# A change to a kernel

A Trainium2 kernel in Tile for eight cores. Each change is traced through the code before it is run; then its result is given, and at the end why.

## The inputs

From the reference program:

~~~python
kernel_name = 'mk_vit_tower_d1_tok_img256_r4_34f72c'
~~~

The reference program's inputs, by name, type and shape, before any split over the cores:

~~~text
x: bfloat16 [16, 1, 128, 512]
L0_tok_W: bfloat16 [64, 64]
L0_tok_b: bfloat16 [64]
L0_tok_pos_embed: bfloat16 [1, 1024, 64]
L0_attn_Wk: bfloat16 [64, 64]
L0_attn_bk: bfloat16 [64]
L0_attn_Wq: bfloat16 [64, 64]
L0_attn_bq: bfloat16 [64]
L0_attn_Wv: bfloat16 [64, 64]
L0_attn_bv: bfloat16 [64]
L0_attn_Wr: bfloat16 [64, 64]
L0_attn_br: bfloat16 [64]
L0_ffn_gate_w: bfloat16 [64, 16]
L0_ffn_gate_b: bfloat16 [16]
L0_ffn_w1: bfloat16 [16, 64, 128]
L0_ffn_w2: bfloat16 [16, 64, 128]
L0_ffn_w3: bfloat16 [16, 128, 64]
~~~

## The kernel

This version passes the check below.

~~~python
from concourse import mybir, bass
BF = mybir.dt.bfloat16
F32 = mybir.dt.float32
ALU = mybir.AluOpType
ACT = mybir.ActivationFunctionType
AX = mybir.AxisListType
EPS = 1e-5
def input_shard_spec():
    return {"x": (("core_a", "core_b", "hbm"), None, None, None)}
def kernel(tc, ins, outs):
    nc = tc.nc
    out = outs[0]
    from contextlib import ExitStack
    with ExitStack() as st:
        cp = st.enter_context(tc.tile_pool(name="const", bufs=1))
        wp = st.enter_context(tc.tile_pool(name="work", bufs=1))
        rp = st.enter_context(tc.tile_pool(name="rot", bufs=3))
        hp = st.enter_context(tc.tile_pool(name="hps", bufs=1, space=bass.MemoryType.PSUM))
        ps = st.enter_context(tc.tile_pool(name="ps", bufs=6, space=bass.MemoryType.PSUM))
        def bank(dt=F32):
            return ps.tile([128, 512 if dt == F32 else 1024], dt, tag="b", name="b")
        nc.scalar.preload_act_table_set("natural_log_exp_and_others")
        X = cp.tile([128, 8, 128], BF, name="X")
        xs = ins["x"].rearrange("i o (m r) (q f) -> (i o m) q r f", r=8, q=4)
        wst = cp.tile([64, 5, 64], BF, name="wst")
        rows = cp.tile([1, 3, 64], BF, name="rows")
        cols = cp.tile([128, 2], BF, name="cols")
        pos = cp.tile([64, 1024], BF, name="pos")
        gw = cp.tile([128, 16], BF, name="gw")
        w1 = cp.tile([128, 16, 128], BF, name="w1")
        w2 = cp.tile([128, 16, 128], BF, name="w2")
        w3 = cp.tile([128, 16, 64], BF, name="w3")
        nc.sync.dma_start(out=X[0:128:4, :, :], in_=xs[:, 0, :, :])
        nc.scalar.dma_start(out=X[1:128:4, :, :], in_=xs[:, 1, :, :])
        nc.gpsimd.dma_start(out=wst[:, 0, :], in_=ins["L0_tok_W"][:, :])
        nc.sync.dma_start(out=X[2:128:4, :, :], in_=xs[:, 2, :, :])
        nc.scalar.dma_start(out=X[3:128:4, :, :], in_=xs[:, 3, :, :])
        nc.sync.dma_start(out=pos[:], in_=ins["L0_tok_pos_embed"].rearrange("o (c j) e -> (o c) (j e)", j=16))
        nc.sync.dma_start(out=rows[:, 0, :], in_=ins["L0_tok_b"][None, :])
        nc.sync.dma_start(out=wst[:, 1, :], in_=ins["L0_attn_Wk"][:, :])
        nc.sync.dma_start(out=wst[:, 2, :], in_=ins["L0_attn_Wq"][:, :])
        nc.sync.dma_start(out=wst[:, 3, :], in_=ins["L0_attn_Wv"][:, :])
        nc.sync.dma_start(out=rows[:, 1, :], in_=ins["L0_attn_bq"][None, :])
        nc.sync.dma_start(out=cols[0:64, 0:1], in_=ins["L0_attn_bq"][:, None])
        nc.sync.dma_start(out=cols[64:128, 0:1], in_=ins["L0_attn_bq"][:, None])
        nc.sync.dma_start(out=wst[:, 4, :], in_=ins["L0_attn_Wr"][:, :])
        nc.sync.dma_start(out=cols[0:64, 1:2], in_=ins["L0_attn_bv"][:, None])
        nc.sync.dma_start(out=rows[:, 2, :], in_=ins["L0_attn_br"][None, :])
        gb = cp.tile([1, 16], BF, name="gb")
        nc.sync.dma_start(out=gb[:], in_=ins["L0_ffn_gate_b"][None, :])
        nc.sync.dma_start(out=gw[0:64, :], in_=ins["L0_ffn_gate_w"][:, :])
        nc.sync.dma_start(out=gw[64:128, :], in_=ins["L0_ffn_gate_w"][:, :])
        for t, n in ((w1, "L0_ffn_w1"), (w2, "L0_ffn_w2")):
            sw = ins[n].rearrange("e d h -> d e h")
            nc.sync.dma_start(out=t[0:64], in_=sw)
            nc.sync.dma_start(out=t[64:128], in_=sw)
        nc.sync.dma_start(out=w3[:], in_=ins["L0_ffn_w3"].rearrange("e h o -> h e o"))
        epst = cp.tile([128, 1], F32, name="epst")
        nc.vector.memset(epst[:], EPS)
        idf = cp.tile([128, 128], F32, name="idf")
        nc.gpsimd.memset(idf[:], 1.0)
        nc.gpsimd.affine_select(out=idf[:], in_=idf[:], compare_op=ALU.is_equal, fill=0.0, base=0,
                                pattern=[[-1, 128]], channel_multiplier=1)
        idb = cp.tile([128, 128], BF, name="idb")
        nc.gpsimd.tensor_copy(idb[:], idf[:])
        ones = cp.tile([128, 128], BF, name="ones")
        nc.gpsimd.memset(ones[:], 1.0)
        id2 = cp.tile([64, 2, 64], BF, name="id2")
        nc.gpsimd.tensor_copy(id2[:], idb[0:64, 0:64][:, None, :].to_broadcast([64, 2, 64]))
        mask = cp.tile([128, 16, 8], BF, name="mask")
        nc.gpsimd.memset(mask[:], 1.0)
        nc.gpsimd.affine_select(out=mask[:], in_=mask[:], compare_op=ALU.is_ge, fill=0.0, base=0,
                                pattern=[[-8, 16], [0, 8]], channel_multiplier=1)
        nc.gpsimd.affine_select(out=mask[:], in_=mask[:], compare_op=ALU.is_ge, fill=0.0, base=7,
                                pattern=[[8, 16], [0, 8]], channel_multiplier=-1)
        maskf = mask[:].rearrange("p a b -> p (a b)")
        sel = cp.tile([128, 8, 128], BF, name="sel")
        nc.gpsimd.memset(sel[:], 1.0)
        nc.gpsimd.affine_select(out=sel[:], in_=sel[:], compare_op=ALU.is_ge, fill=0.0, base=7,
                                pattern=[[-128, 8], [-1, 128]], channel_multiplier=8)
        nc.gpsimd.affine_select(out=sel[:], in_=sel[:], compare_op=ALU.is_ge, fill=0.0, base=0,
                                pattern=[[128, 8], [1, 128]], channel_multiplier=-8)
        bqc = cp.tile([128, 1], F32, name="bqc")
        nc.gpsimd.tensor_copy(bqc[:], cols[:, 0:1])
        gwf = cp.tile([128, 16], F32, name="gwf")
        nc.gpsimd.tensor_copy(gwf[:], gw[:])
        wst2 = cp.tile([64, 5, 2, 64], BF, name="wst2")
        bd = cp.tile([128, 4, 128], BF, name="bd")
        nc.vector.memset(bd[:], 0.0)
        wrT = cp.tile([128, 64], BF, name="wrT")
        def prep(lo, hi):
            nc.vector.tensor_copy(wst2[:, lo:hi], wst[:, lo:hi, None, :].to_broadcast([64, hi - lo, 2, 64]))
            wps = bank(BF)
            for i in range(lo, hi):
                nc.tensor.transpose(wps[:, i * 64:(i + 1) * 64],
                                    wst2[:, i, :, :].rearrange("p a b -> p (a b)"), idb[0:64, 0:64])
            wv = wps[:, 0:320].rearrange("p (i o) -> p i o", o=64)
            m = min(hi, 4)
            nc.vector.tensor_copy(bd[0:64, lo:m, 0:64], wv[0:64, lo:m, :])
            nc.vector.tensor_copy(bd[64:128, lo:m, 64:128], wv[64:128, lo:m, :])
            if hi == 5:
                nc.vector.tensor_copy(wrT[:], wv[:, 4, :])
        prep(0, 1)
        h = [hp.tile([128, 8, 64], F32, name=f"h{i}") for i in range(2)]
        for i in range(2):
            nc.tensor.matmul(h[i][:], id2[:].rearrange("p a b -> p (a b)"), pos[:, i * 512:(i + 1) * 512], start=True, stop=False,
                             skip_group_check=True)
            nc.tensor.matmul(h[i][:], ones[0:1, :], rows[:, 0:1, :].to_broadcast([1, 8, 64]),
                             start=False, stop=False, skip_group_check=True)
        XT = wp.tile([128, 8, 128], BF, name="XT")
        Xr = wp.tile([128, 16, 8, 8], BF, name="Xr")
        xv = X[:].rearrange("p r (j c) -> p j r c", c=8)
        nc.vector.tensor_copy(Xr[:, 0:8], xv[:, 0:8])
        nc.scalar.copy(Xr[:, 8:16], xv[:, 8:16])
        xps = bank(BF)
        for j2 in range(8):
            nc.tensor.transpose(xps[:, j2 * 128:(j2 + 1) * 128], Xr[:, 2 * j2:2 * j2 + 2].rearrange("p j r c -> p (j r c)"), idb[:])
        for i in range(2):
            eng = nc.vector.tensor_copy if i == 0 else nc.scalar.copy
            eng(XT[:, 4 * i:4 * i + 4, :].rearrange("p a b -> p (a b)"), xps[:, i * 512:(i + 1) * 512])
        for j2 in range(8):
            nc.tensor.matmul(h[j2 // 4][:, 2 * (j2 % 4):2 * (j2 % 4) + 2, :], XT[:, j2, :], bd[:, 0, :],
                             start=False, stop=False, skip_group_check=True)
        prep(1, 5)
        def layernorm(i, dst):
            src = h[i][:]
            sq = rp.tile([128, 8, 64], F32, name="sq")
            nc.scalar.activation(sq[:], src, ACT.Square)
            s = rp.tile([128, 8], F32, name="s")
            nc.vector.tensor_reduce(s[:], src, AX.X, ALU.add)
            m = rp.tile([128, 8], F32, name="m")
            nc.vector.tensor_scalar(m[:], s[:], 1.0 / 64, None, op0=ALU.mult)
            xc = rp.tile([128, 8, 64], F32, name="xc")
            nc.vector.tensor_tensor(xc[:], src, m[:][:, :, None].to_broadcast([128, 8, 64]), ALU.subtract)
            ss = rp.tile([128, 8], F32, name="ss")
            nc.vector.tensor_reduce(ss[:], sq[:], AX.X, ALU.add)
            m2 = rp.tile([128, 8], F32, name="m2")
            nc.vector.tensor_tensor(m2[:], m[:], m[:], ALU.mult)
            v = rp.tile([128, 8], F32, name="v")
            nc.vector.scalar_tensor_tensor(v[:], ss[:], 1.0 / 64, m2[:], ALU.mult, ALU.subtract)
            lnv = rp.tile([128, 8], F32, name="lnv")
            nc.scalar.activation(lnv[:], v[:], ACT.Ln, bias=epst[:])
            r = rp.tile([128, 8], F32, name="r")
            nc.scalar.activation(r[:], lnv[:], ACT.Exp, scale=-0.5)
            nc.vector.tensor_tensor(dst, xc[:], r[:][:, :, None].to_broadcast([128, 8, 64]), ALU.mult)
        xn = wp.tile([128, 16, 64], F32, name="xn")
        xnb = wp.tile([128, 16, 64], BF, name="xnb")
        for i in range(2):
            layernorm(i, xn[:, 8 * i:8 * i + 8, :])
            nc.scalar.copy(xnb[:, 8 * i:8 * i + 8, :], xn[:, 8 * i:8 * i + 8, :])
        xnbf = xnb[:].rearrange("p j e -> p (j e)")
        xlo = wp.tile([128, 16, 64], BF, name="xlo")
        for i in range(2):
            nc.gpsimd.tensor_tensor(xlo[:, 8 * i:8 * i + 8, :], xn[:, 8 * i:8 * i + 8, :],
                                    xnb[:, 8 * i:8 * i + 8, :], ALU.subtract)
        kmx = wp.tile([128, 2], F32, name="kmx")
        for i in range(2):
            kp = bank()
            nc.tensor.matmul(kp[:], bd[:, 1, :], xnbf[:, i * 512:(i + 1) * 512], start=True, stop=True)
            nc.vector.tensor_reduce(kmx[:, i:i + 1], kp[:], AX.X, ALU.max)
        nkm2 = wp.tile([128, 1], BF, name="nkm2")
        nc.vector.tensor_reduce(nkm2[:], kmx[:], AX.X, ALU.max, negate=True)
        nqm = wp.tile([128, 8, 16], BF, name="nqm")
        for i in range(2):
            qp = bank()
            nc.tensor.matmul(qp[:], ones[0:1, :], rows[:, 1:2, :].to_broadcast([1, 8, 64]),
                             start=True, stop=False, skip_group_check=True)
            for c in range(4):
                s0 = (4 * i + c) * 128
                nc.tensor.matmul(qp[:, c * 128:(c + 1) * 128], xnbf[:, s0:s0 + 128], bd[:, 2, :],
                                 start=False, stop=True, skip_group_check=True)
            nc.vector.tensor_reduce(nqm[:, 4 * i:4 * i + 4, :],
                                    qp[:].rearrange("p (c g k) -> p c g k", g=16, k=8), AX.X, ALU.max, negate=True)
        nqps = bank(BF)
        nc.tensor.transpose(nqps[:, 0:128], nqm[:].rearrange("p c g -> p (c g)"), idb[:])
        nqT = wp.tile([128, 128], BF, name="nqT")
        nc.vector.tensor_copy(nqT[:], nqps[:, 0:128])
        vT = wp.tile([128, 8, 128], BF, name="vT")
        for i in range(2):
            vp = bank()
            for c in range(4):
                s0 = (4 * i + c) * 128
                nc.tensor.matmul(vp[:, c * 128:(c + 1) * 128], xnbf[:, s0:s0 + 128], bd[:, 3, :],
                                 start=(c == 0), stop=True, skip_group_check=True)
            nc.vector.tensor_copy(vT[:, 4 * i:4 * i + 4, :].rearrange("p a b -> p (a b)"), vp[:])
        eK = wp.tile([128, 8, 128], BF, name="eK")
        for i in range(2):
            kp = bank()
            nc.tensor.matmul(kp[:], nkm2[:].to_broadcast([128, 128]),
                             idb[:][:, None, :].to_broadcast([128, 4, 128]),
                             start=True, stop=False, skip_group_check=True)
            for c in range(4):
                s0 = (4 * i + c) * 128
                nc.tensor.matmul(kp[:, c * 128:(c + 1) * 128], xnbf[:, s0:s0 + 128], bd[:, 1, :],
                                 start=False, stop=True, skip_group_check=True)
            nc.scalar.activation(eK[:, 4 * i:4 * i + 4, :].rearrange("p a b -> p (a b)"), kp[:], ACT.Exp)
        eQ = wp.tile([128, 1024], BF, name="eQ")
        Qn = wp.tile([128, 1024], BF, name="Qn")
        for i in range(2):
            qp = bank()
            nc.tensor.matmul(qp[:], bd[:, 2, :], xnbf[:, i * 512:(i + 1) * 512], start=True, stop=False,
                             skip_group_check=True)
            for c in range(4):
                nc.tensor.matmul(qp[:, c * 128:(c + 1) * 128], sel[:, 4 * i + c, :], nqT[:],
                                 start=False, stop=True, skip_group_check=True)
            nc.scalar.activation(eQ[:, i * 512:(i + 1) * 512], qp[:], ACT.Exp, bias=bqc[:])
            sp = bank()
            nc.tensor.matmul(sp[:], maskf, eQ[:, i * 512:(i + 1) * 512], start=True, stop=True)
            rq = rp.tile([128, 512], F32, name="rq")
            lq = rp.tile([128, 512], F32, name="lq")
            nc.scalar.activation(lq[:], sp[:], ACT.Ln)
            nc.scalar.activation(rq[:], lq[:], ACT.Exp, scale=-1.0)
            nc.vector.tensor_tensor(Qn[:, i * 512:(i + 1) * 512], eQ[:, i * 512:(i + 1) * 512], rq[:], ALU.mult)
        cps = bank()
        kps = bank()
        for c in range(8):
            nc.tensor.matmul(cps[:, 0:128], vT[:, c, :], eK[:, c, :], start=(c == 0), stop=(c == 7))
            nc.tensor.matmul(kps[:, 0:1], eK[:, c, :], ones[:, 0:1], start=(c == 0), stop=(c == 7))
        cT = wp.tile([128, 128], BF, name="cT")
        nc.vector.tensor_tensor(cT[:], cps[:, 0:128], maskf, ALU.mult)
        rk = wp.tile([128, 1], F32, name="rk")
        nc.vector.reciprocal(rk[:], kps[:, 0:1])
        mps = bank()
        nc.tensor.matmul(mps[:, 0:64], cT[:], wrT[:], start=True, stop=True)
        M = wp.tile([128, 64], BF, name="M")
        nc.vector.tensor_scalar(M[:], mps[:, 0:64], rk[:], None, op0=ALU.mult)
        def rows64(t):
            return t.rearrange("c (p j) -> c p j", j=16)
        xh, xl, Qs = rows64(xnbf), rows64(xlo[:].rearrange("p j e -> p (j e)")), rows64(Qn[:])
        def addT(pairs, ph):
            for lhs, rhs in pairs:
                for jj in range(8):
                    for img in range(2):
                        i = img ^ ph
                        r = slice(64 * img, 64 * img + 64)
                        nc.tensor.matmul(h[i][r, jj, :], lhs[r, :, 8 * i + jj], rhs[r], start=False, stop=False,
                                         skip_group_check=True)
        def full(i, k):
            if k == 0:
                nc.tensor.matmul(h[i][:], ones[0:1, :], rows[:, 2:3, :].to_broadcast([1, 8, 64]),
                                 start=False, stop=False, skip_group_check=True)
            else:
                nc.tensor.matmul(h[i][:], cols[0:64, 1:2].to_broadcast([64, 128]),
                                 wrT[0:64, None, :].to_broadcast([64, 8, 64]),
                                 start=False, stop=False, skip_group_check=True)
        idd = wp.tile([128, 64], BF, name="idd")
        nc.gpsimd.tensor_copy(idd[0:64, :], idb[0:64, 0:64])
        nc.gpsimd.tensor_copy(idd[64:128, :], idb[64:128, 64:128])
        addT([(xh, idd), (xl, idd)], 0)
        full(0, 0)
        full(1, 0)
        addT([(xh, idd), (xl, idd)], 1)
        full(0, 1)
        full(1, 1)
        addT([(Qs, M)], 0)
        nc.tensor.matmul(mps[:, 64:128], cT[:], wrT[:], start=True, stop=True, skip_group_check=True)
        addT([(Qs, M)], 1)
        every = cp.tile([128, 8, 1024], BF, name="every")
        o = [wp.tile([128, 512], BF, name=f"o{i}") for i in range(2)]
        dp = st.enter_context(tc.tile_pool(name="dram", bufs=1, space=bass.MemoryType.DRAM))
        xTb, dbc = [], []
        for i in range(2):
            x2 = rp.tile([128, 8, 64], F32, name="x2")
            layernorm(i, x2[:])
            tp = bank()
            x2f = x2[:].rearrange("p j e -> p (j e)")
            for j2 in range(4):
                nc.tensor.transpose(tp[:, j2 * 128:(j2 + 1) * 128], x2f[:, j2 * 128:(j2 + 1) * 128], idf[:])
            xTf = rp.tile([128, 512], F32, name="xTf")
            nc.scalar.copy(xTf[:], tp[:])
            xb = wp.tile([128, 512], BF, name=f"xTb{i}")
            nc.vector.tensor_copy(xb[:], tp[:])
            xTb.append(xb)
            L = rp.tile([128, 4, 2, 16], F32, name="L")
            lps = [bank(), bank()]
            for par in range(2):
                nc.tensor.matmul(lps[par][:, 0:64], ones[0:1, :],
                                 gb[:, None, :].to_broadcast([1, 4, 16]), start=True, stop=False,
                                 skip_group_check=True)
            for j2 in range(4):
                for par in range(2):
                    r = slice(64 * par, 64 * par + 64)
                    nc.tensor.matmul(lps[par][:, j2 * 16:(j2 + 1) * 16], xTf[r, j2 * 128:(j2 + 1) * 128], gwf[r, :],
                                     start=False, stop=True, skip_group_check=True)
            for par in range(2):
                nc.vector.tensor_copy(L[:, :, par, :], lps[par][:, 0:64].rearrange("p (a b) -> p a b", b=16))
            Lv = L[:].rearrange("p a b e -> p (a b) e")
            mx = rp.tile([128, 8, 8], F32, name="mx")
            for j in range(8):
                nc.vector.max(mx[:, j, :], Lv[:, j, :])
            sm = rp.tile([128, 8], F32, name="sm")
            nc.vector.tensor_tensor(sm[:], mx[:, :, 0], mx[:, :, 1], ALU.add)
            t = rp.tile([128, 8, 16], F32, name="t")
            nc.vector.scalar_tensor_tensor(t[:], sm[:][:, :, None].to_broadcast([128, 8, 16]), -0.5, Lv,
                                           ALU.mult, ALU.add)
            th = rp.tile([128, 8, 16], F32, name="th")
            nc.scalar.activation(th[:], t[:], ACT.Tanh)
            ge = rp.tile([128, 8, 16], F32, name="ge")
            nc.vector.tensor_tensor(ge[:], Lv, mx[:, :, 1:2].to_broadcast([128, 8, 16]), ALU.is_ge)
            nc.vector.tensor_scalar(th[:], th[:], 0.5, 0.5, op0=ALU.mult, op1=ALU.add)
            d = rp.tile([128, 8, 16], BF, name="d")
            nc.vector.tensor_tensor(d[:], th[:], ge[:], ALU.mult)
            dps = bank(BF)
            nc.tensor.transpose(dps[:, 0:128], d[:].rearrange("p j e -> p (j e)"), idb[:])
            dT = rp.tile([128, 128], BF, name="dT")
            nc.vector.tensor_copy(dT[:], dps[:, 0:128])
            dd = dp.tile([2, 16, 4, 128], BF, name=f"dd{i}")
            nc.sync.dma_start(out=dd[:].rearrange("b e a c -> a b e c"), in_=dT[:])
            db = wp.tile([128, 16, 512], BF, name=f"dbc{i}")
            for lo, hi in ((0, 4), (4, 16)):
                for par in range(2):
                    src = dd[par, lo:hi].rearrange("e a c -> (e a c)")[None, :].to_broadcast([64, (hi - lo) * 512])
                    nc.sync.dma_start(out=db[64 * par:64 * par + 64, lo:hi, :].rearrange("p e f -> p (e f)"), in_=src)
            dbc.append(db)
        steps = [(i, e) for i in range(2) for e in range(16)]
        n = len(steps)
        av, bv, hv = {}, {}, {}
        def first(k):
            i, e = steps[k]
            av[k] = [bank(), bank()]
            for par in range(2):
                r = slice(64 * par, 64 * par + 64)
                nc.tensor.matmul(av[k][par][:], w1[r, e, :], xTb[i][r, :], start=True, stop=True)
        def gated(k):
            i, e = steps[k]
            xd = rp.tile([128, 512], BF, name="xd", bufs=4)
            nc.gpsimd.tensor_tensor(xd[:], xTb[i][:], dbc[i][:, e, :], ALU.mult)
            bv[k] = [bank(), bank()]
            for par in range(2):
                r = slice(64 * par, 64 * par + 64)
                nc.tensor.matmul(bv[k][par][:], w2[r, e, :], xd[r, :], start=True, stop=True)
        def hidden(k):
            hv[k] = []
            for par in range(2):
                s1 = rp.tile([128, 512], BF, name="s1", bufs=4)
                nc.scalar.activation(s1[:], av[k][par][:], ACT.Silu)
                hd = rp.tile([128, 512], BF, name="hd", bufs=6)
                if (2 * k + par) % 6 == 5:
                    hb = rp.tile([128, 512], BF, name="hb", bufs=2)
                    nc.scalar.copy(hb[:], bv[k][par][:])
                    nc.vector.tensor_tensor(hd[:], hb[:], s1[:], ALU.mult)
                else:
                    nc.vector.tensor_tensor(hd[:], bv[k][par][:], s1[:], ALU.mult)
                hv[k].append(hd)
        def second(k):
            i, e = steps[k]
            for par in range(2):
                for j2 in range(4):
                    nc.tensor.matmul(h[i][:, 2 * j2 + par, :], hv[k][par][:, j2 * 128:(j2 + 1) * 128], w3[:, e, :],
                                     start=False, stop=(e == 15), skip_group_check=True)
            if e == 15:
                nc.scalar.copy(o[i][:], h[i][:].rearrange("p j e -> p (j e)"))
        with tc.manual_schedule(engines={mybir.EngineType.PE}):
            first(0)
            for k in range(n):
                gated(k)
                if k + 1 < n:
                    first(k + 1)
                hidden(k)
                if k:
                    second(k - 1)
            second(n - 1)
        ov = out.rearrange("(r i) (c j) e -> (i c) r (j e)", i=2, j=16)
        for i in range(2):
            ev = every[:, :, i * 512:(i + 1) * 512]
            with tc.collective(replica_groups=[list(range(8))], shared_outs=[every[:]], sems=1) as cc:
                (recv,) = cc.sems
                cc.remote_dma_broadcast_einops(ev, o[i][:], remote_sem=recv, repeat="R p f -> S p R f")
                cc.wait_inc(recv, 16, acquire=[every[:]])
            nc.sync.dma_start(out=ov[0:64, :, i * 512:(i + 1) * 512], in_=ev[0:64])
            nc.scalar.dma_start(out=ov[64:128, :, i * 512:(i + 1) * 512], in_=ev[64:128])
~~~

## The check

Each version is built for the chip and then run in the instruction-level simulator with its race detector on. The run must end, and the outputs must be finite and agree with the reference within bounds. A version can fail by a data race, a semaphore race, a deadlock, NaN or inf, wrong values, a read of memory that it has not written, or a refusal by the build. The simulator fills memory that was never written with NaN and refuses most reads of bytes that still belong to an earlier tile. Tile gives a tile its slot at its first write; tiles of one tag take their slots in the order in which the code first writes them, while other ready work may be reordered; a deadlock over slots is found when the kernel is built.

## Change 1, to the kernel above

~~~diff
--- before.py
+++ after.py
@@ -19,34 +19,35 @@
         ps = st.enter_context(tc.tile_pool(name="ps", bufs=6, space=bass.MemoryType.PSUM))
         def bank(dt=F32):
             return ps.tile([128, 512 if dt == F32 else 1024], dt, tag="b", name="b")
-        nc.scalar.preload_act_table_set("natural_log_exp_and_others")
         X = cp.tile([128, 8, 128], BF, name="X")
         xs = ins["x"].rearrange("i o (m r) (q f) -> (i o m) q r f", r=8, q=4)
         wst = cp.tile([64, 5, 64], BF, name="wst")
-        rows = cp.tile([1, 3, 64], BF, name="rows")
-        cols = cp.tile([128, 2], BF, name="cols")
-        pos = cp.tile([64, 1024], BF, name="pos")
+        bqr = cp.tile([1, 64], BF, name="bqr")
+        bqb = cp.tile([128, 1], BF, name="bqb")
+        bvc = cp.tile([65, 1], BF, name="bvc")
+        wrb = cp.tile([65, 64], BF, name="wrb")
+        pos = cp.tile([65, 1024], BF, name="pos")
         gw = cp.tile([128, 16], BF, name="gw")
+        gb = cp.tile([1, 16], BF, name="gb")
         w1 = cp.tile([128, 16, 128], BF, name="w1")
         w2 = cp.tile([128, 16, 128], BF, name="w2")
         w3 = cp.tile([128, 16, 64], BF, name="w3")
-        nc.sync.dma_start(out=X[0:128:4, :, :], in_=xs[:, 0, :, :])
-        nc.scalar.dma_start(out=X[1:128:4, :, :], in_=xs[:, 1, :, :])
-        nc.gpsimd.dma_start(out=wst[:, 0, :], in_=ins["L0_tok_W"][:, :])
-        nc.sync.dma_start(out=X[2:128:4, :, :], in_=xs[:, 2, :, :])
-        nc.scalar.dma_start(out=X[3:128:4, :, :], in_=xs[:, 3, :, :])
-        nc.sync.dma_start(out=pos[:], in_=ins["L0_tok_pos_embed"].rearrange("o (c j) e -> (o c) (j e)", j=16))
-        nc.sync.dma_start(out=rows[:, 0, :], in_=ins["L0_tok_b"][None, :])
-        nc.sync.dma_start(out=wst[:, 1, :], in_=ins["L0_attn_Wk"][:, :])
+        for q in range(4):
+            (nc.sync, nc.scalar)[q % 2].dma_start(out=X[q:128:4, :, :], in_=xs[:, q, :, :])
+        nc.sync.dma_start(out=wst[:, 0, :], in_=ins["L0_tok_W"][:, :])
+        nc.scalar.dma_start(out=pos[0:64, :], in_=ins["L0_tok_pos_embed"].rearrange("o (c j) e -> (o c) (j e)", j=16))
+        nc.scalar.dma_start(out=wst[:, 1, :], in_=ins["L0_attn_Wk"][:, :])
+        nc.scalar.preload_act_table_set("natural_log_exp_and_others")
+        nc.sync.dma_start(out=pos[64:65, :].rearrange("o (j e) -> o j e", e=64),
+                          in_=ins["L0_tok_b"][None, None, :].to_broadcast([1, 16, 64]))
         nc.sync.dma_start(out=wst[:, 2, :], in_=ins["L0_attn_Wq"][:, :])
         nc.sync.dma_start(out=wst[:, 3, :], in_=ins["L0_attn_Wv"][:, :])
-        nc.sync.dma_start(out=rows[:, 1, :], in_=ins["L0_attn_bq"][None, :])
-        nc.sync.dma_start(out=cols[0:64, 0:1], in_=ins["L0_attn_bq"][:, None])
-        nc.sync.dma_start(out=cols[64:128, 0:1], in_=ins["L0_attn_bq"][:, None])
         nc.sync.dma_start(out=wst[:, 4, :], in_=ins["L0_attn_Wr"][:, :])
-        nc.sync.dma_start(out=cols[0:64, 1:2], in_=ins["L0_attn_bv"][:, None])
-        nc.sync.dma_start(out=rows[:, 2, :], in_=ins["L0_attn_br"][None, :])
-        gb = cp.tile([1, 16], BF, name="gb")
+        nc.sync.dma_start(out=bqr[:], in_=ins["L0_attn_bq"][None, :])
+        nc.sync.dma_start(out=bqb[0:64, :], in_=ins["L0_attn_bq"][:, None])
+        nc.sync.dma_start(out=bqb[64:128, :], in_=ins["L0_attn_bq"][:, None])
+        nc.sync.dma_start(out=bvc[0:64, :], in_=ins["L0_attn_bv"][:, None])
+        nc.sync.dma_start(out=wrb[64:65, :], in_=ins["L0_attn_br"][None, :])
         nc.sync.dma_start(out=gb[:], in_=ins["L0_ffn_gate_b"][None, :])
         nc.sync.dma_start(out=gw[0:64, :], in_=ins["L0_ffn_gate_w"][:, :])
         nc.sync.dma_start(out=gw[64:128, :], in_=ins["L0_ffn_gate_w"][:, :])
@@ -55,74 +56,93 @@
             nc.sync.dma_start(out=t[0:64], in_=sw)
             nc.sync.dma_start(out=t[64:128], in_=sw)
         nc.sync.dma_start(out=w3[:], in_=ins["L0_ffn_w3"].rearrange("e h o -> h e o"))
+        ones = cp.tile([128, 128], BF, name="ones")
+        nc.vector.memset(ones[:], 1.0)
         epst = cp.tile([128, 1], F32, name="epst")
         nc.vector.memset(epst[:], EPS)
+        nc.vector.memset(bvc[64:65, :], 1.0)
         idf = cp.tile([128, 128], F32, name="idf")
         nc.gpsimd.memset(idf[:], 1.0)
         nc.gpsimd.affine_select(out=idf[:], in_=idf[:], compare_op=ALU.is_equal, fill=0.0, base=0,
                                 pattern=[[-1, 128]], channel_multiplier=1)
         idb = cp.tile([128, 128], BF, name="idb")
-        nc.gpsimd.tensor_copy(idb[:], idf[:])
-        ones = cp.tile([128, 128], BF, name="ones")
-        nc.gpsimd.memset(ones[:], 1.0)
-        id2 = cp.tile([64, 2, 64], BF, name="id2")
-        nc.gpsimd.tensor_copy(id2[:], idb[0:64, 0:64][:, None, :].to_broadcast([64, 2, 64]))
-        mask = cp.tile([128, 16, 8], BF, name="mask")
-        nc.gpsimd.memset(mask[:], 1.0)
-        nc.gpsimd.affine_select(out=mask[:], in_=mask[:], compare_op=ALU.is_ge, fill=0.0, base=0,
-                                pattern=[[-8, 16], [0, 8]], channel_multiplier=1)
-        nc.gpsimd.affine_select(out=mask[:], in_=mask[:], compare_op=ALU.is_ge, fill=0.0, base=7,
-                                pattern=[[8, 16], [0, 8]], channel_multiplier=-1)
-        maskf = mask[:].rearrange("p a b -> p (a b)")
-        sel = cp.tile([128, 8, 128], BF, name="sel")
-        nc.gpsimd.memset(sel[:], 1.0)
-        nc.gpsimd.affine_select(out=sel[:], in_=sel[:], compare_op=ALU.is_ge, fill=0.0, base=7,
-                                pattern=[[-128, 8], [-1, 128]], channel_multiplier=8)
-        nc.gpsimd.affine_select(out=sel[:], in_=sel[:], compare_op=ALU.is_ge, fill=0.0, base=0,
-                                pattern=[[128, 8], [1, 128]], channel_multiplier=-8)
-        bqc = cp.tile([128, 1], F32, name="bqc")
-        nc.gpsimd.tensor_copy(bqc[:], cols[:, 0:1])
-        gwf = cp.tile([128, 16], F32, name="gwf")
-        nc.gpsimd.tensor_copy(gwf[:], gw[:])
-        wst2 = cp.tile([64, 5, 2, 64], BF, name="wst2")
+        nc.vector.tensor_copy(idb[:], idf[:])
         bd = cp.tile([128, 4, 128], BF, name="bd")
         nc.vector.memset(bd[:], 0.0)
+        selT = cp.tile([128, 1152], BF, name="selT")
+        nc.vector.memset(selT[:], 0.0)
+        gwf = cp.tile([128, 2, 16], F32, name="gwf")
+        nc.vector.memset(gwf[:], 0.0)
+        id2 = cp.tile([65, 2, 64], BF, name="id2")
+        nc.gpsimd.memset(id2[64:65], 1.0)
+        nc.gpsimd.tensor_copy(id2[0:64], idf[0:64, 0:64][:, None, :].to_broadcast([64, 2, 64]))
+        wst2 = cp.tile([64, 5, 2, 64], BF, name="wst2")
+        nc.gpsimd.tensor_copy(wst2[:, 0:1], wst[:, 0:1, None, :].to_broadcast([64, 1, 2, 64]))
+        mask = cp.tile([128, 16, 8], BF, name="mask")
+        sel = cp.tile([128, 8, 128], BF, name="sel")
+        idd = wp.tile([128, 64], BF, name="idd")
+        bqc = cp.tile([128, 1], F32, name="bqc")
         wrT = cp.tile([128, 64], BF, name="wrT")
+        def late_constants():
+            nc.gpsimd.memset(mask[:], 1.0)
+            nc.gpsimd.affine_select(out=mask[:], in_=mask[:], compare_op=ALU.is_ge, fill=0.0, base=0,
+                                    pattern=[[-8, 16], [0, 8]], channel_multiplier=1)
+            nc.gpsimd.affine_select(out=mask[:], in_=mask[:], compare_op=ALU.is_ge, fill=0.0, base=7,
+                                    pattern=[[8, 16], [0, 8]], channel_multiplier=-1)
+            nc.gpsimd.memset(sel[:], 1.0)
+            nc.gpsimd.affine_select(out=sel[:], in_=sel[:], compare_op=ALU.is_ge, fill=0.0, base=7,
+                                    pattern=[[-128, 8], [-1, 128]], channel_multiplier=8)
+            nc.gpsimd.affine_select(out=sel[:], in_=sel[:], compare_op=ALU.is_ge, fill=0.0, base=0,
+                                    pattern=[[128, 8], [1, 128]], channel_multiplier=-8)
+            nc.gpsimd.tensor_copy(selT[:].rearrange("p (c x) -> p c x", x=144)[:, :, 0:16],
+                                  mask[:, :, 0][:, None, :].to_broadcast([128, 8, 16]))
+            nc.gpsimd.tensor_copy(idd[0:64, :], idb[0:64, 0:64])
+            nc.gpsimd.tensor_copy(idd[64:128, :], idb[64:128, 64:128])
+            nc.gpsimd.tensor_copy(bqc[:], bqb[:])
+            nc.gpsimd.tensor_copy(gwf[0:64, 0, :], gw[0:64, :])
+            nc.gpsimd.tensor_copy(gwf[64:128, 1, :], gw[64:128, :])
+        maskf = mask[:].rearrange("p a b -> p (a b)")
+        def warm(n):
+            t = bank()
+            for _ in range(n):
+                nc.tensor.matmul(t[:], ones[:], ones[:][:, None, :].to_broadcast([128, 4, 128]), start=True, stop=True)
         def prep(lo, hi):
-            nc.vector.tensor_copy(wst2[:, lo:hi], wst[:, lo:hi, None, :].to_broadcast([64, hi - lo, 2, 64]))
             wps = bank(BF)
             for i in range(lo, hi):
                 nc.tensor.transpose(wps[:, i * 64:(i + 1) * 64],
                                     wst2[:, i, :, :].rearrange("p a b -> p (a b)"), idb[0:64, 0:64])
             wv = wps[:, 0:320].rearrange("p (i o) -> p i o", o=64)
             m = min(hi, 4)
-            nc.vector.tensor_copy(bd[0:64, lo:m, 0:64], wv[0:64, lo:m, :])
-            nc.vector.tensor_copy(bd[64:128, lo:m, 64:128], wv[64:128, lo:m, :])
+            eng = nc.vector.tensor_copy if lo == 0 else nc.scalar.copy
+            eng(bd[0:64, lo:m, 0:64], wv[0:64, lo:m, :])
+            eng(bd[64:128, lo:m, 64:128], wv[64:128, lo:m, :])
             if hi == 5:
-                nc.vector.tensor_copy(wrT[:], wv[:, 4, :])
+                eng(wrT[:], wv[:, 4, :])
+                eng(wrb[0:64, :], wv[0:64, 4, :])
+        pe = st.enter_context(tc.manual_schedule(engines={mybir.EngineType.PE}))
+        warm(6)
         prep(0, 1)
         h = [hp.tile([128, 8, 64], F32, name=f"h{i}") for i in range(2)]
-        for i in range(2):
-            nc.tensor.matmul(h[i][:], id2[:].rearrange("p a b -> p (a b)"), pos[:, i * 512:(i + 1) * 512], start=True, stop=False,
-                             skip_group_check=True)
-            nc.tensor.matmul(h[i][:], ones[0:1, :], rows[:, 0:1, :].to_broadcast([1, 8, 64]),
-                             start=False, stop=False, skip_group_check=True)
         XT = wp.tile([128, 8, 128], BF, name="XT")
         Xr = wp.tile([128, 16, 8, 8], BF, name="Xr")
         xv = X[:].rearrange("p r (j c) -> p j r c", c=8)
-        nc.vector.tensor_copy(Xr[:, 0:8], xv[:, 0:8])
-        nc.scalar.copy(Xr[:, 8:16], xv[:, 8:16])
-        xps = bank(BF)
+        for i in range(2):
+            nc.vector.tensor_copy(Xr[:, 8 * i:8 * i + 8], xv[:, 8 * i:8 * i + 8])
+        xps = [bank(BF) for i in range(2)]
         for j2 in range(8):
-            nc.tensor.transpose(xps[:, j2 * 128:(j2 + 1) * 128], Xr[:, 2 * j2:2 * j2 + 2].rearrange("p j r c -> p (j r c)"), idb[:])
+            nc.tensor.transpose(xps[j2 // 4][:, (j2 % 4) * 128:(j2 % 4 + 1) * 128],
+                                Xr[:, 2 * j2:2 * j2 + 2].rearrange("p j r c -> p (j r c)"), idb[:])
         for i in range(2):
             eng = nc.vector.tensor_copy if i == 0 else nc.scalar.copy
-            eng(XT[:, 4 * i:4 * i + 4, :].rearrange("p a b -> p (a b)"), xps[:, i * 512:(i + 1) * 512])
-        for j2 in range(8):
-            nc.tensor.matmul(h[j2 // 4][:, 2 * (j2 % 4):2 * (j2 % 4) + 2, :], XT[:, j2, :], bd[:, 0, :],
-                             start=False, stop=False, skip_group_check=True)
-        prep(1, 5)
-        def layernorm(i, dst):
+            eng(XT[:, 4 * i:4 * i + 4, :].rearrange("p a b -> p (a b)"), xps[i][:, 0:512])
+        for i in range(2):
+            nc.tensor.matmul(h[i][:], id2[:].rearrange("p a b -> p (a b)"), pos[:, i * 512:(i + 1) * 512],
+                             start=True, stop=False, skip_group_check=True)
+            for j2 in range(4 * i, 4 * i + 4):
+                nc.tensor.matmul(h[i][:, 2 * (j2 % 4):2 * (j2 % 4) + 2, :], XT[:, j2, :], bd[:, 0, :],
+                                 start=False, stop=False, skip_group_check=True)
+        nc.gpsimd.tensor_copy(wst2[:, 1:5], wst[:, 1:5, None, :].to_broadcast([64, 4, 2, 64]))
+        def layernorm(i, dst, xc):
             src = h[i][:]
             sq = rp.tile([128, 8, 64], F32, name="sq")
             nc.scalar.activation(sq[:], src, ACT.Square)
@@ -130,8 +150,13 @@
             nc.vector.tensor_reduce(s[:], src, AX.X, ALU.add)
             m = rp.tile([128, 8], F32, name="m")
             nc.vector.tensor_scalar(m[:], s[:], 1.0 / 64, None, op0=ALU.mult)
-            xc = rp.tile([128, 8, 64], F32, name="xc")
-            nc.vector.tensor_tensor(xc[:], src, m[:][:, :, None].to_broadcast([128, 8, 64]), ALU.subtract)
+            mb = m[:][:, :, None].to_broadcast([128, 8, 64])
+            if i:
+                hc = rp.tile([128, 8, 64], F32, name="hc")
+                nc.scalar.copy(hc[:], src)
+                nc.gpsimd.tensor_tensor(xc, hc[:], mb, ALU.subtract)
+            else:
+                nc.vector.tensor_tensor(xc, src, mb, ALU.subtract)
             ss = rp.tile([128, 8], F32, name="ss")
             nc.vector.tensor_reduce(ss[:], sq[:], AX.X, ALU.add)
             m2 = rp.tile([128, 8], F32, name="m2")
@@ -142,28 +167,29 @@
             nc.scalar.activation(lnv[:], v[:], ACT.Ln, bias=epst[:])
             r = rp.tile([128, 8], F32, name="r")
             nc.scalar.activation(r[:], lnv[:], ACT.Exp, scale=-0.5)
-            nc.vector.tensor_tensor(dst, xc[:], r[:][:, :, None].to_broadcast([128, 8, 64]), ALU.mult)
+            nc.vector.tensor_tensor(dst, xc, r[:][:, :, None].to_broadcast([128, 8, 64]), ALU.mult)
+            return r
+        warm(4)
+        xc = wp.tile([128, 16, 64], F32, name="xc")
+        xnb = wp.tile([128, 16, 64], BF, name="xnb")
+        rstd = [layernorm(i, xnb[:, 8 * i:8 * i + 8, :], xc[:, 8 * i:8 * i + 8, :]) for i in range(2)]
+        xnbf = xnb[:].rearrange("p j e -> p (j e)")
+        late_constants()
+        prep(1, 5)
+        warm(8)
         xn = wp.tile([128, 16, 64], F32, name="xn")
-        xnb = wp.tile([128, 16, 64], BF, name="xnb")
-        for i in range(2):
-            layernorm(i, xn[:, 8 * i:8 * i + 8, :])
-            nc.scalar.copy(xnb[:, 8 * i:8 * i + 8, :], xn[:, 8 * i:8 * i + 8, :])
-        xnbf = xnb[:].rearrange("p j e -> p (j e)")
         xlo = wp.tile([128, 16, 64], BF, name="xlo")
         for i in range(2):
-            nc.gpsimd.tensor_tensor(xlo[:, 8 * i:8 * i + 8, :], xn[:, 8 * i:8 * i + 8, :],
-                                    xnb[:, 8 * i:8 * i + 8, :], ALU.subtract)
+            hs = slice(8 * i, 8 * i + 8)
+            nc.gpsimd.tensor_tensor(xn[:, hs, :], xc[:, hs, :], rstd[i][:][:, :, None].to_broadcast([128, 8, 64]), ALU.mult)
+            nc.gpsimd.tensor_tensor(xlo[:, hs, :], xn[:, hs, :], xnb[:, hs, :], ALU.subtract)
+        nqm = wp.tile([128, 8, 16], BF, name="nqm")
         kmx = wp.tile([128, 2], F32, name="kmx")
-        for i in range(2):
-            kp = bank()
-            nc.tensor.matmul(kp[:], bd[:, 1, :], xnbf[:, i * 512:(i + 1) * 512], start=True, stop=True)
-            nc.vector.tensor_reduce(kmx[:, i:i + 1], kp[:], AX.X, ALU.max)
-        nkm2 = wp.tile([128, 1], BF, name="nkm2")
-        nc.vector.tensor_reduce(nkm2[:], kmx[:], AX.X, ALU.max, negate=True)
-        nqm = wp.tile([128, 8, 16], BF, name="nqm")
+        vT = wp.tile([128, 8, 128], BF, name="vT")
+        kps = []
         for i in range(2):
             qp = bank()
-            nc.tensor.matmul(qp[:], ones[0:1, :], rows[:, 1:2, :].to_broadcast([1, 8, 64]),
+            nc.tensor.matmul(qp[:], ones[0:1, :], bqr[:, None, :].to_broadcast([1, 8, 64]),
                              start=True, stop=False, skip_group_check=True)
             for c in range(4):
                 s0 = (4 * i + c) * 128
@@ -171,29 +197,23 @@
                                  start=False, stop=True, skip_group_check=True)
             nc.vector.tensor_reduce(nqm[:, 4 * i:4 * i + 4, :],
                                     qp[:].rearrange("p (c g k) -> p c g k", g=16, k=8), AX.X, ALU.max, negate=True)
-        nqps = bank(BF)
-        nc.tensor.transpose(nqps[:, 0:128], nqm[:].rearrange("p c g -> p (c g)"), idb[:])
-        nqT = wp.tile([128, 128], BF, name="nqT")
-        nc.vector.tensor_copy(nqT[:], nqps[:, 0:128])
-        vT = wp.tile([128, 8, 128], BF, name="vT")
-        for i in range(2):
+            kp = bank()
+            nc.tensor.matmul(kp[:], bd[:, 1, :], xnbf[:, i * 512:(i + 1) * 512], start=True, stop=True)
+            kps.append(kp)
             vp = bank()
             for c in range(4):
                 s0 = (4 * i + c) * 128
                 nc.tensor.matmul(vp[:, c * 128:(c + 1) * 128], xnbf[:, s0:s0 + 128], bd[:, 3, :],
                                  start=(c == 0), stop=True, skip_group_check=True)
-            nc.vector.tensor_copy(vT[:, 4 * i:4 * i + 4, :].rearrange("p a b -> p (a b)"), vp[:])
-        eK = wp.tile([128, 8, 128], BF, name="eK")
-        for i in range(2):
-            kp = bank()
-            nc.tensor.matmul(kp[:], nkm2[:].to_broadcast([128, 128]),
-                             idb[:][:, None, :].to_broadcast([128, 4, 128]),
-                             start=True, stop=False, skip_group_check=True)
-            for c in range(4):
-                s0 = (4 * i + c) * 128
-                nc.tensor.matmul(kp[:, c * 128:(c + 1) * 128], xnbf[:, s0:s0 + 128], bd[:, 1, :],
-                                 start=False, stop=True, skip_group_check=True)
-            nc.scalar.activation(eK[:, 4 * i:4 * i + 4, :].rearrange("p a b -> p (a b)"), kp[:], ACT.Exp)
+            nc.scalar.copy(vT[:, 4 * i:4 * i + 4, :].rearrange("p a b -> p (a b)"), vp[:])
+        for i in range(2):
+            nc.vector.tensor_reduce(kmx[:, i:i + 1], kps[i][:], AX.X, ALU.max)
+        nqps = bank(BF)
+        nc.tensor.transpose(nqps[:, 0:128], nqm[:].rearrange("p c g -> p (c g)"), idb[:])
+        nqT = wp.tile([128, 128], BF, name="nqT")
+        nc.vector.tensor_copy(nqT[:], nqps[:, 0:128])
+        nkm = wp.tile([128, 1], F32, name="nkm")
+        nc.vector.tensor_reduce(nkm[:], kmx[:], AX.X, ALU.max, negate=True)
         eQ = wp.tile([128, 1024], BF, name="eQ")
         Qn = wp.tile([128, 1024], BF, name="Qn")
         for i in range(2):
@@ -204,26 +224,10 @@
                 nc.tensor.matmul(qp[:, c * 128:(c + 1) * 128], sel[:, 4 * i + c, :], nqT[:],
                                  start=False, stop=True, skip_group_check=True)
             nc.scalar.activation(eQ[:, i * 512:(i + 1) * 512], qp[:], ACT.Exp, bias=bqc[:])
-            sp = bank()
-            nc.tensor.matmul(sp[:], maskf, eQ[:, i * 512:(i + 1) * 512], start=True, stop=True)
-            rq = rp.tile([128, 512], F32, name="rq")
-            lq = rp.tile([128, 512], F32, name="lq")
-            nc.scalar.activation(lq[:], sp[:], ACT.Ln)
-            nc.scalar.activation(rq[:], lq[:], ACT.Exp, scale=-1.0)
-            nc.vector.tensor_tensor(Qn[:, i * 512:(i + 1) * 512], eQ[:, i * 512:(i + 1) * 512], rq[:], ALU.mult)
-        cps = bank()
-        kps = bank()
-        for c in range(8):
-            nc.tensor.matmul(cps[:, 0:128], vT[:, c, :], eK[:, c, :], start=(c == 0), stop=(c == 7))
-            nc.tensor.matmul(kps[:, 0:1], eK[:, c, :], ones[:, 0:1], start=(c == 0), stop=(c == 7))
-        cT = wp.tile([128, 128], BF, name="cT")
-        nc.vector.tensor_tensor(cT[:], cps[:, 0:128], maskf, ALU.mult)
-        rk = wp.tile([128, 1], F32, name="rk")
-        nc.vector.reciprocal(rk[:], kps[:, 0:1])
-        mps = bank()
-        nc.tensor.matmul(mps[:, 0:64], cT[:], wrT[:], start=True, stop=True)
-        M = wp.tile([128, 64], BF, name="M")
-        nc.vector.tensor_scalar(M[:], mps[:, 0:64], rk[:], None, op0=ALU.mult)
+        eKo = wp.tile([128, 1024], BF, name="eKo")
+        ks = wp.tile([128, 2], F32, name="ks")
+        for i in range(2):
+            nc.scalar.activation(eKo[:, i * 512:(i + 1) * 512], kps[i][:], ACT.Exp, bias=nkm[:], accum_out=ks[:, i:i + 1])
         def rows64(t):
             return t.rearrange("c (p j) -> c p j", j=16)
         xh, xl, Qs = rows64(xnbf), rows64(xlo[:].rearrange("p j e -> p (j e)")), rows64(Qn[:])
@@ -235,33 +239,60 @@
                         r = slice(64 * img, 64 * img + 64)
                         nc.tensor.matmul(h[i][r, jj, :], lhs[r, :, 8 * i + jj], rhs[r], start=False, stop=False,
                                          skip_group_check=True)
-        def full(i, k):
-            if k == 0:
-                nc.tensor.matmul(h[i][:], ones[0:1, :], rows[:, 2:3, :].to_broadcast([1, 8, 64]),
-                                 start=False, stop=False, skip_group_check=True)
-            else:
-                nc.tensor.matmul(h[i][:], cols[0:64, 1:2].to_broadcast([64, 128]),
-                                 wrT[0:64, None, :].to_broadcast([64, 8, 64]),
-                                 start=False, stop=False, skip_group_check=True)
-        idd = wp.tile([128, 64], BF, name="idd")
-        nc.gpsimd.tensor_copy(idd[0:64, :], idb[0:64, 0:64])
-        nc.gpsimd.tensor_copy(idd[64:128, :], idb[64:128, 64:128])
-        addT([(xh, idd), (xl, idd)], 0)
-        full(0, 0)
-        full(1, 0)
-        addT([(xh, idd), (xl, idd)], 1)
-        full(0, 1)
-        full(1, 1)
+        def full(i):
+            nc.tensor.matmul(h[i][:], bvc[:].to_broadcast([65, 128]),
+                             wrb[:, None, :].to_broadcast([65, 8, 64]),
+                             start=False, stop=False, skip_group_check=True)
+        addT([(xh, idd)], 0)
+        full(0)
+        sps = bank()
+        for c in range(8):
+            nc.tensor.matmul(sps[:, 0:128], selT[:, c * 128:(c + 1) * 128], eQ[:, c * 128:(c + 1) * 128],
+                             start=(c == 0), stop=(c == 7))
+        lq = wp.tile([128, 128], F32, name="lq")
+        rq = wp.tile([128, 128], BF, name="rq")
+        nc.scalar.activation(lq[:], sps[:, 0:128], ACT.Ln)
+        nc.scalar.activation(rq[:], lq[:], ACT.Exp, scale=-1.0)
+        ekp = bank(BF)
+        eK = wp.tile([128, 8, 128], BF, name="eK")
+        for c in range(8):
+            nc.tensor.transpose(ekp[:, c * 128:(c + 1) * 128], eKo[:, c * 128:(c + 1) * 128], idb[:])
+        for i in range(2):
+            nc.vector.tensor_copy(eK[:, 4 * i:4 * i + 4, :].rearrange("p a b -> p (a b)"), ekp[:, i * 512:(i + 1) * 512])
+        addT([(xh, idd)], 1)
+        full(1)
+        for i in range(2):
+            qb = bank()
+            for c in range(4):
+                nc.tensor.matmul(qb[:, c * 128:(c + 1) * 128], sel[:, 4 * i + c, :], rq[:],
+                                 start=(c == 0), stop=True, skip_group_check=True)
+            nc.vector.tensor_tensor(Qn[:, i * 512:(i + 1) * 512], eQ[:, i * 512:(i + 1) * 512], qb[:], ALU.mult)
+        cps = bank()
+        for c in range(8):
+            nc.tensor.matmul(cps[:, 0:128], vT[:, c, :], eK[:, c, :], start=(c == 0), stop=(c == 7))
+        cT = wp.tile([128, 128], BF, name="cT")
+        nc.vector.tensor_tensor(cT[:], cps[:, 0:128], maskf, ALU.mult)
+        kst = wp.tile([128, 1], F32, name="kst")
+        nc.vector.tensor_tensor(kst[:], ks[:, 0:1], ks[:, 1:2], ALU.add)
+        rk = wp.tile([128, 1], F32, name="rk")
+        nc.vector.reciprocal(rk[:], kst[:])
+        mps = bank()
+        nc.tensor.matmul(mps[:, 0:64], cT[:], wrT[:], start=True, stop=True)
+        M = wp.tile([128, 64], BF, name="M")
+        nc.vector.tensor_scalar(M[:], mps[:, 0:64], rk[:], None, op0=ALU.mult)
+        addT([(xl, idd)], 0)
+        nc.tensor.matmul(mps[:, 64:128], cT[:], wrT[:], start=True, stop=True, skip_group_check=True)
+        addT([(xl, idd), (Qs, M)], 1)
+        nc.tensor.matmul(mps[:, 128:192], cT[:], wrT[:], start=True, stop=True, skip_group_check=True)
         addT([(Qs, M)], 0)
-        nc.tensor.matmul(mps[:, 64:128], cT[:], wrT[:], start=True, stop=True, skip_group_check=True)
-        addT([(Qs, M)], 1)
         every = cp.tile([128, 8, 1024], BF, name="every")
         o = [wp.tile([128, 512], BF, name=f"o{i}") for i in range(2)]
         dp = st.enter_context(tc.tile_pool(name="dram", bufs=1, space=bass.MemoryType.DRAM))
         xTb, dbc = [], []
         for i in range(2):
             x2 = rp.tile([128, 8, 64], F32, name="x2")
-            layernorm(i, x2[:])
+            x2c = rp.tile([128, 8, 64], F32, name="x2c")
+            layernorm(i, x2[:], x2c[:])
             tp = bank()
             x2f = x2[:].rearrange("p j e -> p (j e)")
             for j2 in range(4):
@@ -269,22 +300,15 @@
             xTf = rp.tile([128, 512], F32, name="xTf")
             nc.scalar.copy(xTf[:], tp[:])
             xb = wp.tile([128, 512], BF, name=f"xTb{i}")
-            nc.vector.tensor_copy(xb[:], tp[:])
+            nc.scalar.copy(xb[:], tp[:])
             xTb.append(xb)
-            L = rp.tile([128, 4, 2, 16], F32, name="L")
-            lps = [bank(), bank()]
-            for par in range(2):
-                nc.tensor.matmul(lps[par][:, 0:64], ones[0:1, :],
-                                 gb[:, None, :].to_broadcast([1, 4, 16]), start=True, stop=False,
-                                 skip_group_check=True)
+            lps = bank()
+            nc.tensor.matmul(lps[:, 0:128], ones[0:1, :], gb[:, None, :].to_broadcast([1, 8, 16]),
+                             start=True, stop=False, skip_group_check=True)
             for j2 in range(4):
-                for par in range(2):
-                    r = slice(64 * par, 64 * par + 64)
-                    nc.tensor.matmul(lps[par][:, j2 * 16:(j2 + 1) * 16], xTf[r, j2 * 128:(j2 + 1) * 128], gwf[r, :],
-                                     start=False, stop=True, skip_group_check=True)
-            for par in range(2):
-                nc.vector.tensor_copy(L[:, :, par, :], lps[par][:, 0:64].rearrange("p (a b) -> p a b", b=16))
-            Lv = L[:].rearrange("p a b e -> p (a b) e")
+                nc.tensor.matmul(lps[:, j2 * 32:(j2 + 1) * 32], xTf[:, j2 * 128:(j2 + 1) * 128],
+                                 gwf[:].rearrange("p a b -> p (a b)"), start=False, stop=True, skip_group_check=True)
+            Lv = lps[:, 0:128].rearrange("p (j e) -> p j e", e=16)
             mx = rp.tile([128, 8, 8], F32, name="mx")
             for j in range(8):
                 nc.vector.max(mx[:, j, :], Lv[:, j, :])
@@ -297,20 +321,20 @@
             nc.scalar.activation(th[:], t[:], ACT.Tanh)
             ge = rp.tile([128, 8, 16], F32, name="ge")
             nc.vector.tensor_tensor(ge[:], Lv, mx[:, :, 1:2].to_broadcast([128, 8, 16]), ALU.is_ge)
-            nc.vector.tensor_scalar(th[:], th[:], 0.5, 0.5, op0=ALU.mult, op1=ALU.add)
             d = rp.tile([128, 8, 16], BF, name="d")
-            nc.vector.tensor_tensor(d[:], th[:], ge[:], ALU.mult)
+            nc.vector.scalar_tensor_tensor(d[:], th[:], 1.0, ge[:], ALU.add, ALU.mult)
             dps = bank(BF)
             nc.tensor.transpose(dps[:, 0:128], d[:].rearrange("p j e -> p (j e)"), idb[:])
             dT = rp.tile([128, 128], BF, name="dT")
-            nc.vector.tensor_copy(dT[:], dps[:, 0:128])
+            nc.vector.tensor_scalar(dT[:], dps[:, 0:128], 0.5, None, op0=ALU.mult)
             dd = dp.tile([2, 16, 4, 128], BF, name=f"dd{i}")
             nc.sync.dma_start(out=dd[:].rearrange("b e a c -> a b e c"), in_=dT[:])
             db = wp.tile([128, 16, 512], BF, name=f"dbc{i}")
             for lo, hi in ((0, 4), (4, 16)):
                 for par in range(2):
                     src = dd[par, lo:hi].rearrange("e a c -> (e a c)")[None, :].to_broadcast([64, (hi - lo) * 512])
-                    nc.sync.dma_start(out=db[64 * par:64 * par + 64, lo:hi, :].rearrange("p e f -> p (e f)"), in_=src)
+                    eng = nc.sync if par == 0 else nc.gpsimd if i == 0 else nc.sync
+                    eng.dma_start(out=db[64 * par:64 * par + 64, lo:hi, :].rearrange("p e f -> p (e f)"), in_=src)
             dbc.append(db)
         steps = [(i, e) for i in range(2) for e in range(16)]
         n = len(steps)
@@ -350,16 +374,15 @@
                                      start=False, stop=(e == 15), skip_group_check=True)
             if e == 15:
                 nc.scalar.copy(o[i][:], h[i][:].rearrange("p j e -> p (j e)"))
-        with tc.manual_schedule(engines={mybir.EngineType.PE}):
-            first(0)
-            for k in range(n):
-                gated(k)
-                if k + 1 < n:
-                    first(k + 1)
-                hidden(k)
-                if k:
-                    second(k - 1)
-            second(n - 1)
+        first(0)
+        for k in range(n):
+            gated(k)
+            if k + 1 < n:
+                first(k + 1)
+            hidden(k)
+            if k:
+                second(k - 1)
+        second(n - 1)
         ov = out.rearrange("(r i) (c j) e -> (i c) r (j e)", i=2, j=16)
         for i in range(2):
             ev = every[:, :, i * 512:(i + 1) * 512]
~~~

### Trace

1. The hunks in order.
   - Loads: `rows` and `cols` become `bqr`, `bqb`, `bvc[65,1]`, `wrb[65,64]` and a 65th row of `pos`; queues change and the table preload moves.
   - Constants: `ones` and `idb` move to Vector; `id2` has 65 rows; `selT[128,1152]` and zeroed `gwf[128,2,16]` are new; the rest moves into `late_constants()`.
   - `warm(n)`: matmuls into a tag "b" bank that nothing reads.
   - `prep` takes `wst2` from GpSimd and copies with Scalar when `lo` is 1; the PE manual schedule opens before it.
   - X path: two `xps` banks, one biased `pos` matmul.
   - `layernorm` takes `xc`, uses `hc` and GpSimd for `i=1`, returns `r`.
   - Attention: `kps` is kept, `eKo` with `accum_out`, PE transposes to `eK`, the Q sum through `selT`, reordered `addT`/`full`.
   - Gate: one `lps` bank, halving moved to `dT`, some DMAs moved to GpSimd.
   - The expert loop loses its own manual block.

2. Are all rows of the 65-row operands written? `pos[0:64]` comes from the embedding and `pos[64:65]` from `L0_tok_b` repeated 16 times, 16·64 = 1024. `id2[64:65]` is set to 1.0 and `id2[0:64]` is the doubled identity. `id2.T @ pos` is therefore pos[b] + tok_b for both images, replacing the two old matmuls. `bvc[64:65]` is 1.0 with rows 0-63 from `bv`; `wrb[64:65]` is `br`, and `eng(wrb[0:64, :], wv[0:64, 4, :])` fills the rest. `full(i)` gives bv·WrT + br once per h bank, as `full(i,0)` plus `full(i,1)` did. Each engine access starts at partition 0 or 64.

3. `prep(0,1)` transposes `wst2[:,0]`, copied by GpSimd before it. `prep(1,5)` writes columns 64..319 of `wps` and reads `wv[:,1:4]` and `wv[:,4]`, all written. The copy of `wst2[:, 1:5]` precedes it in the code. Scalar reads bf16 PSUM, a read the Trainium skill's PSUM page allows. No unwritten column is read.

4. Is a late constant read before its write? `late_constants()` runs before `prep(1,5)`; `sel`, `maskf`, `idd`, `bqc`, `selT` and `gwf` are first read later, in the eQ, cT, addT, sps and gate code. `maskf` is only a view when defined earlier. Closed by the position of the call.

5. Does `selT` pick the right rows? Blocks sit at 144c..144c+15. Window c begins at 128c, so its own block is at offset 16c. For c=0 block 1 is at 144, outside the 128 columns; for c=3 block 2 is at 288, below 384, and block 4 is at 576, above 511; for c=7 block 7 is at offset 112..127. So row 16c+g of `sps` sums head group g in chunk c. Rows from the other windows receive zeros, so the eight accumulated products fill all 128 rows with positive sums, and Ln is safe. `sel` holds m = 16c + p//8, so `sel[:,4i+c,:]` times `rq` returns each row's reciprocal to its eight channels. `qb` starts at c=0 only; that clears the bank's bits, so c=1..3 overwrite their own columns. `rq` is now bf16, adding about 0.4% at most to a factor already rounded into bf16 `Qn`.

6. K softmax: `kps[i]` is [channel,512], `nkm` is minus its maximum over both halves in fp32, so Exp is at most 1 and each sum at least 1. `accum_out` gives two fp32 columns of `ks`, added into `kst`; this replaces the ones matmul. `ekp` transposes all eight 128-column chunks, filling exactly 1024 bf16 columns, one 2 KiB bank. `eK[:,c,:]` is position by channel, as before. `rk` scales the rows of `mps`, indexed by K channel. The values agree.

7. Can six bank slots deadlock under PE program order? qp0, kp0, vp0, qp1, kp1, vp1 take all six. `nqps` needs one free: qp0 is freed by its `nqm` reduce and vp0 by its copy, neither depending on later PE work. The eQ pair takes slots freed by qp1 or vp tiles while both kps stay held. The kps are freed by eKo, which needs only `kmx` and `nkm`. Then sps, ekp, qb0, qb1, cps, mps reuse freed slots; ekp's transposes need eKo, which needs no PE work after them. The expert loop peaks at av[k], bv[k], av[k+1] = 6, and `hidden(k)` frees four before `gated(k+1)` asks for two. No cycle.

8. Do rotating SBUF tags block? `r` has three slots: the first two are held for `xn`, the third goes to the gate's first layernorm, and the fourth waits for `rstd[0]`'s GpSimd read, issued far earlier in code. `hc` and `x2c` have two uses each. SBUF growth in `wp` and `cp` is under 10 KiB, against about 19 KiB dropped from `rp` by `xc`, `rq`, `lq` and `L`, with 12 KiB added by `hc` and `x2c`. Space likely closes.

9. Engine rules: GpSimd must not touch PSUM. For `i=1` Scalar copies `src` into `hc` and GpSimd reads `hc` and `m`, both SBUF. `xn` and `xlo` read SBUF. `Lv` is now PSUM, but each Vector use pairs it with SBUF `sm` or `mx`, so one PSUM tensor input only. `Qn` reads SBUF `eQ` and PSUM `qb`. No quadrant mismatch is added.

10. Different row tiles on one bank are the sharpest PSUM hazard. `addT(...,0)` sends rows 0-63 to h[0] and rows 64-127 to h[1]; phase 1 swaps. After `addT([(xh, idd)], 0)` come `full(0)` and then K=128 sps matmuls and transposes before phase 1. After phase 1 come `full(1)`, qb, cps and mps with K=128. Phase 0 of `xl` is followed by the K=128 `mps[:, 64:128]` matmul, then phase 1 with xl and Qs, then `mps[:, 128:192]`, then phase 0 of Qs. Every swap has a full-array matmul, kept there by the manual PE order; what keeps the row tiles apart is that each `addT` matmul writes `h[i][r]` from `lhs[r]` and `rhs[r]`, so rows 0-63 and rows 64-127 never write one quadrant of a bank. The mps fillers write the bank M reads, but Tile orders same-bank accesses of two engines. Closed.

11. Gate: rows 0-63 of `xTf` meet `gwf[0:64,0]`, rows 64-127 meet `gwf[64:128,1]`, and zeros elsewhere, so 32 columns per j2 are (par, expert) and `Lv` index j = 2·j2+par. The old two-bank row split is no longer needed because these matmuls have K=128. (th+1)·ge halved in `dT` equals the old gate. The GpSimd DMAs copy bf16 to bf16 without transpose and depend on `dd` through Tile.

12. `warm` reads `ones`, written whole by Vector; its bank is never read, and its start=True matmuls finish in PE order. Does the manual schedule spanning the collective matter? The printed collective names no tensor instruction; the builder's handling is not shown. The expert-loop PE order is unchanged.

13. No fault was found. The riskiest new access is the reordered row-tiled `addT` into shared h banks, closed by the output rows `r`, which keep the two row tiles in different quadrants. What remains is rounding in `rq` shifting a close top-2 choice, and builder behaviour around the long manual block. The forecast is a pass.

Verdict before the run: it passes the check (chance of passing: 83 in 100).

### Result

The version passed the check.

## Why change 1 passed

A near version was refused by the build:

~~~text
ValueError: I-225 (InstTensorTensor): ins[0], tensor 'h0_183', is in PSUM, which the Pool engine (nc.gpsimd) cannot read or write, and the compiler refuses it. Issue this instruction on nc.vector or nc.scalar, or give it a tensor in SBUF
~~~

From that version to this one:

~~~diff
--- before.py
+++ after.py
@@ -21,5 +21,5 @@
             return ps.tile([128, 512 if dt == F32 else 1024], dt, tag="b", name="b")
         X = cp.tile([128, 8, 128], BF, name="X")
-        xs = ins["x"].rearrange("i o (m r) (q f) -> i (o m) q r f", r=8, q=4)
+        xs = ins["x"].rearrange("i o (m r) (q f) -> (i o m) q r f", r=8, q=4)
         wst = cp.tile([64, 5, 64], BF, name="wst")
         bqr = cp.tile([1, 64], BF, name="bqr")
@@ -33,13 +33,13 @@
         w2 = cp.tile([128, 16, 128], BF, name="w2")
         w3 = cp.tile([128, 16, 64], BF, name="w3")
-        nc.scalar.dma_start(out=wst[:, 0, :], in_=ins["L0_tok_W"][:, :])
-        for i, eng in ((0, nc.sync), (1, nc.scalar)):
-            eng.dma_start(out=X[64 * i:64 * i + 64, :, :], in_=xs[i])
+        for q in range(4):
+            (nc.sync, nc.scalar)[q % 2].dma_start(out=X[q:128:4, :, :], in_=xs[:, q, :, :])
+        nc.sync.dma_start(out=wst[:, 0, :], in_=ins["L0_tok_W"][:, :])
+        nc.scalar.dma_start(out=pos[0:64, :], in_=ins["L0_tok_pos_embed"].rearrange("o (c j) e -> (o c) (j e)", j=16))
         nc.scalar.dma_start(out=wst[:, 1, :], in_=ins["L0_attn_Wk"][:, :])
-        nc.scalar.dma_start(out=wst[:, 2, :], in_=ins["L0_attn_Wq"][:, :])
         nc.scalar.preload_act_table_set("natural_log_exp_and_others")
-        nc.sync.dma_start(out=pos[0:64, :], in_=ins["L0_tok_pos_embed"].rearrange("o (c j) e -> (o c) (j e)", j=16))
         nc.sync.dma_start(out=pos[64:65, :].rearrange("o (j e) -> o j e", e=64),
                           in_=ins["L0_tok_b"][None, None, :].to_broadcast([1, 16, 64]))
+        nc.sync.dma_start(out=wst[:, 2, :], in_=ins["L0_attn_Wq"][:, :])
         nc.sync.dma_start(out=wst[:, 3, :], in_=ins["L0_attn_Wv"][:, :])
         nc.sync.dma_start(out=wst[:, 4, :], in_=ins["L0_attn_Wr"][:, :])
@@ -151,5 +151,11 @@
             m = rp.tile([128, 8], F32, name="m")
             nc.vector.tensor_scalar(m[:], s[:], 1.0 / 64, None, op0=ALU.mult)
-            nc.gpsimd.tensor_tensor(xc, src, m[:][:, :, None].to_broadcast([128, 8, 64]), ALU.subtract)
+            mb = m[:][:, :, None].to_broadcast([128, 8, 64])
+            if i:
+                hc = rp.tile([128, 8, 64], F32, name="hc")
+                nc.scalar.copy(hc[:], src)
+                nc.gpsimd.tensor_tensor(xc, hc[:], mb, ALU.subtract)
+            else:
+                nc.vector.tensor_tensor(xc, src, mb, ALU.subtract)
             ss = rp.tile([128, 8], F32, name="ss")
             nc.vector.tensor_reduce(ss[:], sq[:], AX.X, ALU.add)
~~~

The easiest place to break was the mean subtraction in `layernorm`, which the change moves partly to GpSimd while `src = h[i][:]` lies in PSUM. The PSUM page of the Trainium skill says GpSimd cannot read or write PSUM.

The passing version keeps the rule on both arms. For `i=1`, `nc.scalar.copy(hc[:], src)` brings the data into SBUF, and `nc.gpsimd.tensor_tensor(xc, hc[:], mb, ALU.subtract)` reads only `hc` and `m`. For `i=0`, `nc.vector.tensor_tensor(xc, src, mb, ALU.subtract)` reads PSUM on an engine that may.

The near version issued `nc.gpsimd.tensor_tensor(xc, src, ...)` for every `i`. Its message names `InstTensorTensor`, `ins[0]` and tensor `h0_183`: the first operand of that subtraction, on the first half. The build stopped there. The near version also loaded `X` and some weights differently; the message says nothing of those lines, and their effect is not run.

The other risk, row tiles swapping between the two h banks, is met in the printed code by the output rows: each `addT` matmul writes `h[i][r]` from `lhs[r]` and `rhs[r]`, so the two row tiles stay in different quadrants of a bank. The detector reported nothing; that settles nothing about the chip.

The trace in hindsight. The forecast was right. Step 9 decided it: it names the PSUM rule, `hc` and both SBUF operands.

One clause of step 9 is false: "each Vector use pairs it with SBUF `sm` or `mx`". The `nc.vector.max` calls read `Lv` alone, which is still one PSUM tensor input, so the conclusion stands.

Step 8's sizes hold. The tiles dropped from `rp` have three slots each of 2 KiB, 2 KiB, 2 KiB and 512 bytes, which make 19.5 KiB. Its "growth in `wp` and `cp` is under 10 KiB" holds: `xc` 4 KiB, `selT` 2.25 KiB, `eKo` 2 KiB and small tiles, less what shrank. With 12 KiB for `hc` and `x2c`, the net growth is near 1.5 KiB, so space closes.

Step 12 rested on unseen builder handling of the long manual block, and the result settles that the build accepts it. The doubt over bf16 `rq` is settled for these inputs.

To carry over. When a change moves elementwise work to GpSimd, trace every operand back to its pool on each arm: a PSUM tile must first be copied to SBUF by Scalar or Vector.
